# A change to a kernel

A Trainium2 kernel in Tile. Each change is traced through the code before it is run; then its result is given, and at the end why.

## The kernel

This version passes the check below. Parts that the changes do not touch are left out, as marked.

~~~python
from contextlib import ExitStack
import concourse.bass as bass
import concourse.tile as tile
from concourse import mybir
from concourse.masks import make_identity
from concourse._compat import with_exitstack
F32 = mybir.dt.float32
U8 = mybir.dt.uint8
I32 = mybir.dt.int32
AF = mybir.ActivationFunctionType
ALU = mybir.AluOpType
AX = mybir.AxisListType
P = 128
# ... lines 14 to 19 left out
def kernel_body(ctx: ExitStack, tc: tile.TileContext, a: dict, out: bass.AP):
    nc = tc.nc
    x, lat = a["x"], a["ctx_1024"]
    B, S, D = x.shape
    M = lat.shape[1]
    wq, wkv, wo = a["L0_xattn_Wq"], a["L0_xattn_Wkv"], a["L0_xattn_Wo"]
    INNER = wq.shape[1]
    DH = 64
    H = INNER // DH
    NC = D // P
    NI = INNER // P
    NT = S // P
    NK = NT + 1
    KEYS = S + M
    E = a["L0_ffn_router_w"].shape[1]
    RH = a["L0_ffn_routed_w1"].shape[2]
    NS, _, SH = a["L0_ffn_shared_w1"].shape
    NRC = RH // P
    NTT = B * NT
    TB = 512
    NTB = B * S // TB
    TPB = TB // P
    NL = 2 * NTT + E - 1
    const = ctx.enter_context(tc.tile_pool(name="const", bufs=1))
# ... lines 44 to 51 stand in the diff
    cs = [ac.tile([M, D], F32, name=f"c{b}") for b in range(B)]
    wkv_c = wkv.rearrange("(c p) f -> p c f", p=P)
    def load_x(b, g):
        nc.sync.dma_start(
            out=xs[b][:, 4 * g : 4 * g + 4, :],
            in_=x[b, 4 * g * P : (4 * g + 4) * P, :].rearrange("(t p) d -> p t d", p=P),
        )
    with tc.manual_schedule(engines={mybir.EngineType.SP}):
        load_x(0, 0)
        load_x(0, 1)
        for b in range(B):
# ... lines 63 to 67 left out
    nc.scalar.dma_start(out=wkv_sb[:, :, :INNER], in_=wkv_c[:, :, :INNER])
    nc.scalar.dma_start(out=wq_sb, in_=wq.rearrange("(c p) f -> p c f", p=P))
    nc.scalar.dma_start(out=wkv_sb[:, :, INNER:], in_=wkv_c[:, :, INNER:])
    def column(name):
        t = ac.tile([P, NC], F32, name=f"col_{name}")
# ... lines 73 to 75 left out
    def head_column(name):
        t = ac.tile([P, 1], F32, name=f"col_{name}")
# ... lines 78 to 110 left out
    nc.vector.tensor_scalar(out=upto, in0=tileno, scalar1=float(P), scalar2=None, op0=ALU.mult)
    mbias = []
    for b in range(B):
        m32 = ac.tile([P, M // 4], I32, name=f"m32_{b}")
        nc.gpsimd.dma_start(out=m32, in_=a["mask"][b].partition_broadcast(P))
        mb = ac.tile([P, M + KEYS], F32, name=f"mbias{b}")
        nc.gpsimd.memset(mb[:, M:KEYS], 0.0)
        for o in (0, KEYS):
            nc.vector.tensor_scalar(
                out=mb[:, o : o + M], in0=m32.bitcast(U8), scalar1=1.0, scalar2=MASKED,
                op0=ALU.subtract, op1=ALU.mult,
            )
        mbias.append(mb)
    dram = ctx.enter_context(tc.tile_pool(name="dram", bufs=1, space=bass.MemoryType.DRAM))
    sorted_x = dram.tile([(NL + 1) * P, D], F32, name="sorted_x")
    sorted_y = dram.tile([NL * P, D], F32, name="sorted_y")
    def zero_fill():
        for i in range(0, (NL + 1) * P, 4 * P):
            nc.sync.dma_start(
                out=sorted_x[i : i + 4 * P, :].rearrange("(p r) d -> p (r d)", p=P), in_=mbias[0][:, M:KEYS]
            )
    h2T = [keep.tile([P, NC, TB], F32, name=f"h2T{i}") for i in range(NTB)]
    h2 = dram.tile([NTT * P, D], F32, name="h2")
    logits = keep.tile([P, NTT, E], F32, name="logits")
    def power(pool, o, v, tag, op, const_):
        n = o.shape[1]
        t = pool.tile([P, NT], F32, tag=tag, name=tag)[: o.shape[0], :n]
        nc.vector.tensor_scalar(out=t, in0=v, scalar1=const_, scalar2=None, op0=op)
# ... lines 139 to 145 stand in the diff
        sm = at.enter_context(tc.tile_pool(name="sm", bufs=4))
        ps_tp = at.enter_context(tc.tile_pool(name="ps_tp", bufs=2, space=bass.MemoryType.PSUM))
        ps_po = at.enter_context(tc.tile_pool(name="ps_po", bufs=1, space=bass.MemoryType.PSUM))
        NB = 5
        SCW = NB * TB
        MID = 2 * TB
        def stats(v, mv):
            st = sm.tile([P, nc.vector.BN_STATS_DIM], F32, tag="st", name="st")[: v.shape[0], :]
            nc.vector.bn_stats(out=st, in_=v)
            nc.vector.bn_aggr(out=mv, in_=st)
        kc = kvp.tile([P, NI, 2, M], F32, name="kc")
        nc.gpsimd.memset(kc, 0.0)
        vc = kvp.tile([P, NI, 2, DH], F32, name="vc")
# ... lines 159 to 165 stand in the diff
                self.kind = next(gen, None)
            def run(self):
                self.kind = next(self.gen, None)
        def run_one(lanes, kinds):
            for lane in lanes:
                while lane and lane[0].kind is None:
                    lane.pop(0)
                if lane and lane[0].kind in kinds:
                    kind = lane[0].kind
                    lane[0].run()
                    return kind
            return None
        def normalized(b, xhT):
            xt, ct = xs[b], cs[b]
            HT = NT // 2
            yield ANY
            mv = [sm.tile([P, HT, 2], F32, name=f"mv{h}", bufs=2) for h in range(2)]
            r1 = [sm.tile([P, HT], F32, name=f"r1{h}", bufs=2) for h in range(2)]
            r2 = [sm.tile([P, HT], F32, name=f"r2{h}", bufs=2) for h in range(2)]
            def two_stats(h, i):
                stats(xt[:, h * HT + i, :], mv[h][:, i, :])
                yield ANY
                stats(xt[:, h * HT + i + 1, :], mv[h][:, i + 1, :])
            def first(h):
                power(sm, r1[h], mv[h][:, :, 1], "ve", ALU.add, LN_EPS)
            def second(h):
                v2 = sm.tile([P, HT], F32, name="v2", bufs=2)
                nc.vector.tensor_tensor(out=v2, in0=mv[h][:, :, 1], in1=r1[h], op=ALU.mult)
                nc.vector.tensor_tensor(out=v2, in0=v2, in1=r1[h], op=ALU.mult)
                power(sm, r2[h], v2, "ve", ALU.add, LN_EPS)
            yield from two_stats(0, 0)
            yield ANY
            yield from two_stats(0, 2)
            first(0)
            yield ANY
            yield from two_stats(1, 0)
            second(0)
            yield ANY
            yield from two_stats(1, 2)
            first(1)
            mvc = sm.tile([P, 2], F32, name="mvc")[:M, :]
            rc = sm.tile([P, 1], F32, name="rc")[:M, :]
            for h in range(2):
                yield ANY
                nc.vector.tensor_tensor(out=r2[h], in0=r2[h], in1=r1[h], op=ALU.mult)
                if h == 0:
                    second(1)
                for i in range(0, HT, 2):
                    xns = []
                    for t in (i, i + 1):
                        xn = wk.tile([P, D], F32, tag="hn", name="xn", bufs=3)
                        nc.vector.tensor_scalar(
                            out=xn, in0=xt[:, h * HT + t, :], scalar1=mv[h][:, t, 0:1], scalar2=r2[h][:, t : t + 1],
                            op0=ALU.subtract, op1=ALU.mult,
                        )
                        xns.append(xn)
                    yield TP
                    pst = transposes_of("pst")
                    for k, xn in enumerate(xns):
                        for c in range(NC):
                            nc.tensor.transpose(pst[:, 2 * c + k, :], xn[:, c * P : (c + 1) * P], ident)
                    o = (h * HT + i) * P
                    for c in range(NC):
                        nc.scalar.activation(
                            xhT[:, c, o : o + 2 * P], pst[:, 2 * c : 2 * c + 2, :].rearrange("p t k -> p (t k)"),
                            AF.Identity, bias=llb[:, c : c + 1], scale=llw[:, c : c + 1],
                        )
                    yield ANY
                if h == 0:
                    yield HALF
            stats(ct, mvc)
            power(sm, rc, mvc[:, 1:2], "ve", ALU.add, LN_EPS)
            yield ANY
            cn = wk.tile([P, D], F32, tag="hn", name="cn", bufs=3)[:M, :]
            nc.vector.tensor_scalar(
                out=cn, in0=ct, scalar1=mvc[:, 0:1], scalar2=rc, op0=ALU.subtract, op1=ALU.mult
            )
            yield TP
            psc = transposes_of("psc")[:, :NC, :M]
            for c in range(NC):
                nc.tensor.transpose(psc[:, c, :], cn[:, c * P : (c + 1) * P], ident[:M, :M])
            for c in range(NC):
                for o in (S, KEYS):
                    nc.scalar.activation(
                        xhT[:, c, o : o + M], psc[:, c, :], AF.Identity,
                        bias=lxb[:, c : c + 1], scale=lxw[:, c : c + 1],
                    )
        def project(pp, xhT, cols, w, w0):
            for c in range(NC):
                nc.tensor.matmul(
                    pp, xhT[:, c, cols], w[:, c, w0 : w0 + INNER], start=(c == 0), stop=(c == NC - 1)
                )
        def norms(pp):
            n = pp.shape[0]
            sq = wk.tile([P, INNER], F32, tag="sq", name="sq", bufs=1)[:n, :]
            nc.scalar.activation(sq, pp, AF.Square)
            ss = sm.tile([P, H], F32, name="ss")[:n, :]
            nc.vector.tensor_reduce(
                out=ss, in_=sq.rearrange("p (h d) -> p h d", d=DH), axis=AX.X, op=ALU.add
            )
            rn = sm.tile([P, H], F32, name="rn")[:n, :]
            power(sm, rn, ss, "se", ALU.max, L2_EPS * L2_EPS)
# ... lines 268 to 274 stand in the diff
                in1=rn.unsqueeze(2).to_broadcast([n, H, DH]),
                op=ALU.mult,
            )
            return nn
        def transposed(nn):
            n = nn.shape[0]
            pt = transposes_of("pt")[:, :, :n]
# ... lines 282 to 291 stand in the diff
            def normalize():
                for which, t, pp, rn in raw:
                    normed.append((which, t, l2_normed(pp, rn)))
                raw.clear()
            def turn(keep_):
                while len(normed) > keep_:
                    which, t, nn = normed.pop(0)
                    pt = transposed(nn)
                    if t == NT:
                        for r in range(2):
                            rows = slice(r * DH, (r + 1) * DH)
                            nc.vector.tensor_scalar(
                                out=kc[rows, :, r, :], in0=pt[rows, :, :], scalar1=ks[rows, :],
                                scalar2=None, op0=ALU.mult,
                            )
                    elif which == "k":
                        nc.vector.tensor_scalar(
                            out=kT[:, :, t * P : (t + 1) * P], in0=pt, scalar1=ks, scalar2=None, op0=ALU.mult
                        )
                    else:
                        nc.scalar.activation(
                            qT[:, :, t * P : (t + 1) * P], pt, AF.Identity, bias=0.0, scale=qs
                        )
            for t in range(NK):
                cols = slice(t * P, min((t + 1) * P, KEYS))
                n = cols.stop - cols.start
                for which in ("k", "q") if t < NT else ("k",):
                    pp = bank(n)
                    project(pp, xhT, cols, wkv_sb if which == "k" else wq_sb, 0)
# ... lines 321 to 326 stand in the diff
                    nc.scalar.copy(v[:, t, :], pv)
                else:
                    for r in range(2):
                        rows = slice(r * DH, (r + 1) * DH)
                        nc.scalar.copy(
                            vc[rows, :, r, :], pv[rows, :].rearrange("p (j r d) -> p j r d", r=2, d=DH)[:, :, r, :]
                        )
                between(t)
            normalize()
            turn(0)
            return kT, qT, v
        TG = 2
        GW = TG * P
        NG = NT // TG
        def attended(b, g, oT, sums):
            xt = xs[b][:, g * TG : (g + 1) * TG, :]
            both = [P, TG, D]
            yield LITTLE
            ri = sm.tile([P, TG, NI, 2], F32, name="ri", bufs=2)
            nc.vector.reciprocal(ri, sums)
            rw = wk.tile([P, TG, NI, P], F32, tag="rw", name="rw", bufs=1)
            nc.gpsimd.tensor_copy(
                rw.rearrange("p t j (r d) -> p (t j r) d", d=DH),
                ri.rearrange("p t j r -> p (t j r)").unsqueeze(2).to_broadcast([P, TG * H, DH]),
            )
            for i in range(TG):
                yield TP
                rt = transposes_of("rt")
                for j in range(NI):
                    nc.tensor.transpose(rt[:, j, :], rw[:, i, j, :], ident)
                rb = wk.tile([P, NI, P], F32, tag="rb", name="rb", bufs=1)
                nc.scalar.copy(rb, rt)
                dst = oT[:, :, i * P : (i + 1) * P]
                nc.gpsimd.tensor_tensor(out=dst, in0=dst, in1=rb, op=ALU.mult)
            yield PO
            y_ps = ps_po.tile([P, TB], F32, tag="po", name="y_ps")
            for i in range(TG):
                for c in range(NI):
                    nc.tensor.matmul(
                        y_ps[:, i * D : (i + 1) * D], oT[:, c, i * P : (i + 1) * P], wo_sb[:, c, :],
                        start=(c == 0), stop=(c == NI - 1),
                    )
            y = wk.tile(both, F32, tag="y", name="y", bufs=1)
            nc.scalar.copy(y.rearrange("p t d -> p (t d)"), y_ps)
            yield ANY
            mv = sm.tile([P, TG, 2], F32, name="mvo")
            for i in range(TG):
                stats(y[:, i, :], mv[:, i, :])
            r = sm.tile([P, TG], F32, name="ro")
            power(sm, r, mv[:, :, 1], "ve", ALU.add, LN_EPS)
            yield ANY
            for i in range(TG):
                nc.vector.tensor_scalar(
                    out=y[:, i, :], in0=y[:, i, :], scalar1=mv[:, i, 0:1], scalar2=r[:, i : i + 1],
                    op0=ALU.subtract, op1=ALU.mult,
                )
            nc.gpsimd.tensor_tensor(out=y, in0=y, in1=low.unsqueeze(1).to_broadcast(both), op=ALU.mult)
            nc.gpsimd.tensor_tensor(out=y, in0=y, in1=lob.unsqueeze(1).to_broadcast(both), op=ALU.add)
            nc.gpsimd.tensor_tensor(out=xt, in0=xt, in1=y, op=ALU.add)
            yield ANY
            mv2 = sm.tile([P, TG, 2], F32, name="mv2")
            for i in range(TG):
                stats(xt[:, i, :], mv2[:, i, :])
            r2 = sm.tile([P, TG], F32, name="r2b")
            power(sm, r2, mv2[:, :, 1], "ve", ALU.add, LN_EPS)
            yield ANY
            hns = []
            for i in range(TG):
                t = g * TG + i
                hn = wk.tile([P, D], F32, tag="hn", name="hn", bufs=3)
                nc.vector.tensor_scalar(
                    out=hn, in0=xt[:, i, :], scalar1=mv2[:, i, 0:1], scalar2=r2[:, i : i + 1],
                    op0=ALU.subtract, op1=ALU.mult,
                )
                nc.sync.dma_start(out=h2[(b * NT + t) * P : (b * NT + t + 1) * P, :], in_=hn)
                hns.append(hn)
            yield TP
            ph = transposes_of("ph")
            for i, hn in enumerate(hns):
                for c in range(NC):
                    nc.tensor.transpose(ph[:, 2 * c + i, :], hn[:, c * P : (c + 1) * P], ident)
            g0 = b * NT + g * TG
            t0 = g0 % TPB
            hT = h2T[g0 // TPB][:, :, t0 * P : t0 * P + GW]
            nc.scalar.copy(hT, ph.rearrange("p (c t) k -> p c (t k)", c=NC))
            if g % 2 == 0:
                return
            yield TP
            pr = transposes_of("pr")
            for i in range(2 * TG):
                for c in range(NC):
                    nc.tensor.matmul(
                        pr[:, 0, i * E : (i + 1) * E], h2T[g0 // TPB][:, c, i * P : (i + 1) * P], rw_sb[:, c, :],
                        start=(c == 0), stop=(c == NC - 1),
                    )
            nc.vector.tensor_copy(
                logits[:, g0 - TG : g0 + TG, :].rearrange("p t e -> p (t e)"), pr[:, 0, : 2 * TG * E]
            )
        def attention(b, kT, qT, v, ps_sc, lanes):
            steps = [(g, j, i) for g in range(NG) for j in range(NI) for i in range(TG)]
            state = {}
            def scores(u, half):
                g, j, i = steps[u]
                t = g * TG + i
                q = qT[:, j, t * P : (t + 1) * P]
                if half == 0:
                    state["sc", u] = ps_sc.tile([P, SCW], F32, tag="sc", name="sc")
                sc = state["sc", u]
                for r in range(2):
                    rows = slice(r * DH, (r + 1) * DH)
# ... lines 437 to 445 left out
            def probs(u):
                g, j, i = steps[u]
                sc = state.pop(("sc", u))
                if i == 0 and j == 0:
                    state["sums", g] = sm.tile([P, TG, NI, 2], F32, name="sums", bufs=3)
# ... lines 451 to 463 left out
            def transpose_probs(u, r):
                g, j, i = steps[u]
                both = state["p", u]
                if r == 0 and i == 0:
                    state["pT", g, j] = big.tile([P, 2 * NT + 1, GW], F32, tag="big", name="pT")
                pT = state["pT", g, j]
                cols = slice(i * P, (i + 1) * P)
                p = both[:, r * (KEYS + M) : r * (KEYS + M) + S]
                for k in range(2):
                    tp = transposes_of("tp")
                    for c in range(4):
                        nc.tensor.transpose(tp[:, c, :], p[:, (4 * k + c) * P : (4 * k + c + 1) * P], ident)
                    dst = pT[:, r * NT + 4 * k : r * NT + 4 * k + 4, cols]
                    if r == 1:
                        nc.scalar.copy(dst, tp)
                    else:
                        nc.vector.tensor_copy(dst, tp)
            def transpose_context(u):
                g, j, i = steps[u]
                tp = transposes_of("tp")
                nc.tensor.transpose(tp[:, 0, :], state.pop(("p", u))[:, S : S + 2 * M], ident)
                nc.vector.tensor_copy(state["pT", g, j][:, 2 * NT, i * P : (i + 1) * P], tp[:, 0, :])
            def weighted(g, j, c):
                if c == 0:
                    state["po"] = ps_po.tile([P, TB], F32, tag="po", name="po")[:, :GW]
                po = state["po"]
                pT = state["pT", g, j]
                if c == NT:
                    nc.tensor.matmul(
                        po, vc[:, j, :, :].rearrange("p r d -> p (r d)"), pT[:, 2 * NT, :], start=False, stop=True
                    )
                else:
                    for r in range(2):
                        h = 2 * j + r
                        nc.tensor.matmul(
                            po[r * DH : (r + 1) * DH, :], v[:, c, h * DH : (h + 1) * DH],
                            pT[:, r * NT + c, :], start=(c == 0), stop=False,
                        )
                if c == NK - 1:
                    if j == 0:
                        state["oT"] = wk.tile([P, NI, GW], F32, tag="oT", name="oT")
# ... lines 505 to 596 stand in the diff
        def choose():
            score = logits
            nc.vector.tensor_scalar(
                out=score, in0=score, scalar1=-1.0, scalar2=87.0, op0=ALU.mult, op1=ALU.min
            )
            nc.scalar.activation(score, score, AF.Exp)
            nc.vector.tensor_scalar(out=score, in0=score, scalar1=1.0, scalar2=None, op0=ALU.add)
            nc.vector.reciprocal(score, score)
            sel = small(every, "sel", tag="t0")
            nc.vector.tensor_tensor(
                out=sel, in0=score, in1=ebias.unsqueeze(1).to_broadcast(every), op=ALU.add
            )
            best = small([P, NTT], "best")
            hot = [small(every, f"hot{k}") for k in range(2)]
            for k in range(2):
# ... lines 612 to 615 left out
                nc.vector.tensor_tensor(
                    out=hot[k], in0=hot[k], in1=revidx.unsqueeze(1).to_broadcast(every), op=ALU.mult
# ... lines 618 to 622 left out
                if k == 0:
                    nc.vector.scalar_tensor_tensor(
                        out=sel, in0=hot[0], scalar=-BIG, in1=sel, op0=ALU.mult, op1=ALU.add
                    )
            both = small(every, "both", tag="t1")
            nc.vector.tensor_tensor(out=both, in0=hot[0], in1=hot[1], op=ALU.add)
            return score, hot, both
        def place(score, hot, both):
# ... lines 631 to 653 left out
            tiles = small([P, E], "tiles")
# ... lines 655 to 665 left out
            past = small([1, NL, E], "past")
            nc.vector.tensor_tensor(
                out=past, in0=ends[:1, :].unsqueeze(1).to_broadcast([1, NL, E]),
                in1=tileno[:1, :].unsqueeze(2).to_broadcast([1, NL, E]), op=ALU.is_le,
            )
            expert = small([1, NL], "expert")
            nc.vector.tensor_reduce(out=expert, in_=past, axis=AX.X, op=ALU.add)
            nc.vector.tensor_scalar(
                out=expert, in0=expert, scalar1=float(E - 1), scalar2=None, op0=ALU.min
            )
            expert_i = small([1, NL], "expert_i", I32)
            nc.vector.tensor_copy(expert_i, expert)
            first = small([P, E], "first")
            nc.vector.tensor_tensor(out=first, in0=ends, in1=tiles, op=ALU.subtract)
            nc.vector.tensor_scalar(out=first, in0=first, scalar1=float(P), scalar2=None, op0=ALU.mult)
            row_ = small(every, "row_")
            nc.vector.tensor_tensor(out=row_, in0=cum, in1=before, op=ALU.add)
            nc.vector.tensor_tensor(out=row_, in0=row_, in1=total, op=ALU.subtract)
            nc.vector.tensor_tensor(
                out=row_, in0=row_, in1=first.unsqueeze(1).to_broadcast(every), op=ALU.add
            )
            rows, gate = [], []
            for k in range(2):
                picked = small(every, "picked", tag="t1")
                nc.vector.tensor_tensor(out=picked, in0=hot[k], in1=row_, op=ALU.mult)
                r = small([P, NTT], f"rows{k}")
                nc.vector.tensor_reduce(out=r, in_=picked, axis=AX.X, op=ALU.add)
                ri = small([P, NTT], f"rows_i{k}", I32)
                nc.vector.tensor_copy(ri, r)
                rows.append(ri)
            for k in range(2):
                nc.vector.tensor_tensor(out=hot[k], in0=hot[k], in1=score, op=ALU.mult)
                gt = small([P, NTT], f"gate{k}")
# ... lines 699 to 723 stand in the diff
                        po, gT[:, f, i * P : (i + 1) * P], sw3[:, f, :],
                        start=(f == 0), stop=(f == SH // P - 1),
# ... lines 726 to 736 stand in the diff
                        in_=hg, in_offset=None,
                    ).ins
                    for other in made:
                        tc.declare_no_dep(ins, other, reason="rows of different tokens or choices")
                    made.append(ins)
            return made
        def routed(expert_i, scattered):
            xT, hid, gTs, es = {}, {}, {}, {}
            def enter(j):
                xr = xp.tile([P, D], F32, name="xr")
                ins = nc.sync.dma_start(out=xr, in_=sorted_x[j * P : (j + 1) * P, :]).ins
                for other in scattered:
                    tc.add_manual_dep(ins, other.name, landed, reason="any of them may write its rows")
                pt = ps_t.tile([P, NC, P], F32, tag="pt", name="ptx")
                for c in range(NC):
                    nc.tensor.transpose(pt[:, c, :], xr[:, c * P : (c + 1) * P], ident)
                xT[j] = xp.tile([P, NC, P], F32, name="xT")
                nc.scalar.copy(xT[j], pt)
            def first(j):
                if j % 8 == 0:
                    n = min(8, NL - j)
                    _, vals = nc.values_load_multi_w_load_instructions(
                        expert_i[:1, j : j + n], engines=[mybir.EngineType.PE], min_val=0, max_val=E - 1,
                        skip_runtime_bounds_check_because="a count of at most E ends, cut at E - 1",
                    )
                    for i in range(n):
                        es[j + i] = vals[i]
                ph = ps_h.tile([P, 2, RH], F32, tag=f"ph{j % 2}", name="phr")
                w = rw12.rearrange("p c e i f -> p c (e i f)")
                for c in range(NC):
                    nc.tensor.matmul(
                        ph.rearrange("p i f -> p (i f)"), xT[j][:, c, :],
                        w[:, c, bass.ds(es[j] * (2 * RH), 2 * RH)],
                        start=(c == 0), stop=(c == NC - 1),
                    )
                sl = xp.tile([P, RH], F32, name="slr")
                nc.scalar.activation(sl, ph[:, 0, :], AF.Silu)
                hid[j] = xp.tile([P, RH], F32, name="hid")
                nc.vector.tensor_tensor(out=hid[j], in0=ph[:, 1, :], in1=sl, op=ALU.mult)
            def turn(j):
                pt = ps_t.tile([P, NRC, P], F32, tag="pt", name="ptg")
                for f in range(NRC):
                    nc.tensor.transpose(pt[:, f, :], hid[j][:, f * P : (f + 1) * P], ident)
                gTs[j] = xp.tile([P, NRC, P], F32, name="gTr")
                nc.vector.tensor_copy(gTs[j], pt)
            def second(j):
                po = ps_o.tile([P, D], F32, tag="po", name="por")
                w = rw3.rearrange("p c e d -> p c (e d)")
                for f in range(NRC):
                    nc.tensor.matmul(
                        po, gTs[j][:, f, :], w[:, f, bass.ds(es[j] * D, D)],
                        start=(f == 0), stop=(f == NRC - 1),
                    )
                y = yp.tile([P, D], F32, name="y")
                nc.scalar.copy(y, po)
                nc.sync.dma_start(out=sorted_y[j * P : (j + 1) * P, :], in_=y)
            for j in range(-2, NL + 1):
                if 0 <= j + 2 < NL:
                    enter(j + 2)
                if 0 <= j + 1 < NL:
                    first(j + 1)
                if 0 <= j < NL:
                    turn(j)
                if 0 <= j - 1 < NL:
                    second(j - 1)
# ... lines 802 to 808 stand in the diff
                )
                nc.vector.scalar_tensor_tensor(
                    out=xt, in0=y, scalar=gate[k][:, g : g + 1], in1=xt, op0=ALU.mult, op1=ALU.add
                )
        def store(g):
# ... lines 814 to 836 stand in the diff
    "L0_xattn_Wq", "L0_xattn_Wkv", "L0_xattn_q_scale", "L0_xattn_k_scale", "L0_xattn_Wo",
    "L0_xattn_ln_o_w", "L0_xattn_ln_o_b",
    "L0_ffn_router_w", "L0_ffn_expert_bias",
    "L0_ffn_shared_w1", "L0_ffn_shared_w2", "L0_ffn_shared_w3",
    "L0_ffn_routed_w1", "L0_ffn_routed_w2", "L0_ffn_routed_w3",
]
def kernel(**inputs):
    import numpy as _np
# ... lines 845 to 858 left out
    args["mask"] = args.pop("mask_BxS2_bk0")
# ... lines 860 to 864 left out
~~~

## The check

Each version is built for the chip and then run in the instruction-level simulator with its race detector on. The run must end, and the outputs must be finite and agree with the reference within bounds. A version can fail by a data race, a semaphore race, a deadlock, NaN or inf, wrong values, a read of memory that it has not written, or a refusal by the build. The simulator fills memory that was never written with NaN and refuses most reads of bytes that still belong to an earlier tile. Tile gives a tile its slot at its first write; tiles of one tag take their slots in the order in which the code first writes them, while other ready work may be reordered; a deadlock over slots is found when the kernel is built. The race detector takes semaphore waits and drains, with what follows from them, as order. Queue order serves between TensorE's matmuls and transposes, except in the row-tile case below; on another engine it does not order a compute instruction's write after an earlier compute instruction's read, whatever the distance. It also counts as data races, when nothing orders them, two engines on one PSUM bank and 32-partition quadrant, reads included; two matmuls from different row tiles of one tiling mode into one bank and quadrant; and two Pool instructions in which different Q7 cores both read or both write the same 16 partitions, the cores being counted from each operand's start partition. A wait on an engine's compute instruction covers its earlier compute instructions. Most reads of SBUF or PSUM bytes last written under another tensor's name are refused, padding included.

## Change 1, to the kernel above

~~~diff
--- before.py
+++ after.py
@@ -44,8 +44,10 @@
     keep = ctx.enter_context(tc.tile_pool(name="keep", bufs=1))
     at = ExitStack()
     ac = at.enter_context(tc.tile_pool(name="ac", bufs=1))
-    wkv_sb = ac.tile([P, NC, 2 * INNER], F32, name="wkv_sb")
-    wq_sb = ac.tile([P, NC, INNER], F32, name="wq_sb")
+    pj = ExitStack()
+    pw = pj.enter_context(tc.tile_pool(name="pw", bufs=1, side="right"))
+    wkv_sb = pw.tile([P, NC, 2 * INNER], F32, name="wkv_sb")
+    wq_sb = pw.tile([P, NC, INNER], F32, name="wq_sb")
     wo_sb = ac.tile([P, NI, D], F32, name="wo_sb")
     rw_sb = const.tile([P, NC, E], F32, name="rw_sb")
     xs = [keep.tile([P, NT, D], F32, name=f"x{b}") for b in range(B)]
@@ -139,7 +141,6 @@
         nc.gpsimd.tensor_tensor(out=o, in0=t, in1=neghalf[: o.shape[0], :n], op=ALU.pow)
     with at:
         kvp = at.enter_context(tc.tile_pool(name="kvp", bufs=1))
-        xp_ = at.enter_context(tc.tile_pool(name="xp_", bufs=1))
         big = at.enter_context(tc.tile_pool(name="big", bufs=2))
         prob = at.enter_context(tc.tile_pool(name="prob", bufs=2))
         wk = at.enter_context(tc.tile_pool(name="wk", bufs=2))
@@ -159,7 +160,7 @@
         nc.gpsimd.memset(vc, 0.0)
         def transposes_of(n):
             return ps_tp.tile([P, 4, P], F32, tag="tp", name=n)
-        ANY, LITTLE, TP, PO, HALF = "any", "little", "tp", "po", "half"
+        ANY, LITTLE, TP, PO, HALF, SHARED = "any", "little", "tp", "po", "half", "shared"
         class Pieces:
             def __init__(self, gen):
                 self.gen = gen
@@ -268,7 +269,7 @@
             return rn
         def l2_normed(pp, rn):
             n = pp.shape[0]
-            nn = wk.tile([P, INNER], F32, tag="nn", name="nn", bufs=3)[:n, :]
+            nn = pw.tile([P, INNER], F32, tag="nn", name="nn", bufs=3)[:n, :]
             nc.vector.tensor_tensor(
                 out=nn.rearrange("p (h d) -> p h d", d=DH),
                 in0=pp.rearrange("p (h d) -> p h d", d=DH),
@@ -282,10 +283,10 @@
             for c in range(NI):
                 nc.tensor.transpose(pt[:, c, :], nn[:, c * P : (c + 1) * P], ident[:n, :n])
             return pt
-        def projections(xhT, ps_pp, between):
+        def projections(xhT, ps_pp, between, before_v):
             kT = kvp.tile([P, NI, S], F32, name="kT")
             qT = kvp.tile([P, NI, S], F32, name="qT")
-            v = kvp.tile([P, NT, INNER], F32, name="v")
+            v = None
             def bank(n):
                 return ps_pp.tile([P, INNER], F32, tag="pp", name="pp")[:n, :]
             raw, normed = [], []
@@ -321,6 +322,10 @@
                     normalize()
                     raw.append((which, t, pp, norms(pp)))
                     turn(1)
+                    if v is None:
+                        before_v(which)
+                if v is None:
+                    v = kvp.tile([P, NT, INNER], F32, name="v")
                 pv = bank(P)
                 project(pv, xhT, slice(t * P, (t + 1) * P), wkv_sb, INNER)
                 if t < NT:
@@ -505,92 +510,138 @@
                     nc.vector.tensor_copy(state["oT"][:, j, :], po)
                     del state["pT", g, j]
             n = len(steps)
+            def values(u):
+                g, j = divmod(u // TG - 1, NI)
+                half = (NK + 1) // 2
+                for c in range(0, half) if u % TG == 0 else range(half, NK):
+                    weighted(g, j, c)
+                if u % TG == TG - 1 and j == NI - 1:
+                    lanes[0].append(Pieces(attended(b, g, state.pop("oT"), state.pop(("sums", g)))))
             scores(0, 0)
             scores(0, 1)
             probs(0)
-            for u in range(n + TG):
-                if u < n:
-                    transpose_probs(u, 0)
+            for u in range(n):
+                transpose_probs(u, 0)
                 if u + 1 < n:
                     scores(u + 1, 0)
                     scores(u + 1, 1)
                 done = run_one(lanes[:1], (ANY, LITTLE, TP) if u % TG else (ANY, LITTLE, TP, PO))
                 if done not in (TP, PO):
-                    run_one(lanes[1:], (TP,))
-                if u < n:
-                    transpose_probs(u, 1)
+                    run_one(lanes[1:2], (TP,))
+                transpose_probs(u, 1)
                 if u + 1 < n:
                     probs(u + 1)
-                w = u // TG - 1
-                if w >= 0:
-                    g, j = divmod(w, NI)
-                    half = (NK + 1) // 2
-                    for c in range(0, half) if u % TG == 0 else range(half, NK):
-                        weighted(g, j, c)
-                run_one(lanes[:1], (LITTLE,)) or run_one(lanes[1:], (ANY, HALF))
-                if u < n:
-                    transpose_context(u)
-                if w >= 0 and u % TG == TG - 1 and j == NI - 1:
-                    lanes[0].append(Pieces(attended(b, g, state.pop("oT"), state.pop(("sums", g)))))
+                if u >= TG:
+                    values(u)
+                run_one(lanes[:1], (LITTLE,)) or run_one(lanes[1:2], (ANY, HALF))
+                transpose_context(u)
                 if u == 2 * NI * TG and b == 0:
                     zero_fill()
-        every_kind = (ANY, LITTLE, TP, PO, HALF)
+            def rest():
+                yield PO
+                for u in range(n, n + TG):
+                    values(u)
+                    yield HALF
+            lanes[0].insert(0, Pieces(rest()))
+        every_kind = (ANY, LITTLE, TP, PO, HALF, SHARED)
         ordered = {
             mybir.EngineType.PE, mybir.EngineType.DVE, mybir.EngineType.Activation,
             mybir.EngineType.Pool, mybir.EngineType.SP,
         }
+        def expert(tb, half, gT):
+            rows = slice(half * GW, (half + 1) * GW)
+            for f in range(SH // P):
+                yield SHARED
+                ph = ps_sh.tile([P, 2, GW], F32, tag="ph", name="ph", bufs=3)
+                for i in range(2):
+                    for c in range(NC):
+                        nc.tensor.matmul(
+                            ph[:, i, :], sw12[:, c, i, f * P : (f + 1) * P], h2T[tb][:, c, rows],
+                            start=(c == 0), stop=(c == NC - 1),
+                        )
+                sl = wk.tile([P, INNER], F32, tag="sq", name="sl", bufs=1)[:, :GW]
+                nc.scalar.activation(sl, ph[:, 0, :], AF.Silu)
+                nc.vector.tensor_tensor(out=gT[:, f, :], in0=ph[:, 1, :], in1=sl, op=ALU.mult)
+            for i in range(TG):
+                yield SHARED
+                po = ps_sh.tile([P, D], F32, tag="po2", name="po2", bufs=2)
+                for f in range(SH // P):
+                    nc.tensor.matmul(
+                        po, gT[:, f, i * P : (i + 1) * P], sw3[:, f, :],
+                        start=(f == 0), stop=(f == SH // P - 1),
+                    )
+                g = tb * TPB + half * TG + i
+                xt = xs[g // NT][:, g % NT, :]
+                nc.vector.tensor_tensor(out=xt, in0=po, in1=xt, op=ALU.add)
         with tc.manual_schedule(engines=ordered):
-            lanes = [[], []]
+            lanes = [[], [], []]
             for b in range(B):
                 if b == 0:
-                    xhT = xp_.tile([P, NC, KEYS + M], F32, name="xhT")
+                    xhT = pw.tile([P, NC, KEYS + M], F32, name="xhT")
                     norm = Pieces(normalized(0, xhT))
                     while norm.kind != HALF:
                         norm.run()
                     lanes[1].append(norm)
-                with tc.tile_pool(name="ps_pp", bufs=NB, space=bass.MemoryType.PSUM) as ps_pp:
+                with tc.tile_pool(name="ps_pp", bufs=NB, space=bass.MemoryType.PSUM, reuse_waits="tile") as ps_pp:
                     def between(t):
-                        for _ in range(4 if b == 0 else 1):
-                            run_one(lanes, every_kind)
-                    kT, qT, v = projections(xhT, ps_pp, between)
-                while run_one(lanes[1:], every_kind):
+                        for _ in range(4 if b == 0 else 2):
+                            run_one(lanes[:2], every_kind)
+                    def before_v(which):
+                        for _ in range(0 if b == 0 else 1 if which == "k" else 2):
+                            run_one(lanes[:1], every_kind)
+                    kT, qT, v = projections(xhT, ps_pp, between, before_v)
+                while run_one(lanes[1:2], every_kind):
                     pass
                 if b + 1 < B:
-                    xhT = xp_.tile([P, NC, KEYS + M], F32, name="xhT")
+                    xhT = pw.tile([P, NC, KEYS + M], F32, name="xhT")
                     lanes[1].append(Pieces(normalized(b + 1, xhT)))
-                with tc.tile_pool(name="ps_sc", bufs=1, space=bass.MemoryType.PSUM) as ps_sc:
+                else:
+                    pj.close()
+                    sw = ctx.enter_context(tc.tile_pool(name="sw", bufs=1, side="right", reuse_waits="tile"))
+                    sw12 = sw.tile([P, NC, 2, SH], F32, name="sw12")
+                    sw3 = sw.tile([P, SH // P, D], F32, name="sw3")
+                    for i, n in enumerate(("w1", "w2")):
+                        for c in range(NC):
+                            nc.sync.dma_start(
+                                out=sw12[:, c, i, :], in_=a[f"L0_ffn_shared_{n}"][0, c * P : (c + 1) * P, :]
+                            )
+                    nc.sync.dma_start(out=sw3, in_=a["L0_ffn_shared_w3"][0].rearrange("(c p) f -> p c f", p=P))
+                with tc.tile_pool(name="ps_sc", bufs=1, space=bass.MemoryType.PSUM, reuse_waits="tile") as ps_sc:
                     attention(b, kT, qT, v, ps_sc, lanes)
-                while run_one(lanes if b == B - 1 else lanes[1:], every_kind):
+                while run_one(lanes[1:2], every_kind):
+                    pass
+            with tc.tile_pool(name="ps_sh", bufs=1, space=bass.MemoryType.PSUM, reuse_waits="tile") as ps_sh:
+                for half in range(2):
+                    gT = prob.tile([P, 2 * KEYS], F32, tag="p", name="gT_")[:, : SH // P * GW]
+                    lanes[2].append(Pieces(expert(0, half, gT.rearrange("p (f t) -> p f t", t=GW))))
+                while run_one(lanes[:1], every_kind):
+                    run_one(lanes[2:], every_kind)
+                while run_one(lanes[2:], every_kind):
                     pass
     with ExitStack() as ff:
-        wr = ff.enter_context(tc.tile_pool(name="wr", bufs=1))
-        hp = ff.enter_context(tc.tile_pool(name="hp", bufs=1))
-        rp = ff.enter_context(tc.tile_pool(name="rp", bufs=1))
-        xp = ff.enter_context(tc.tile_pool(name="xp", bufs=3))
-        yp = ff.enter_context(tc.tile_pool(name="yp", bufs=3))
-        ps_h = ff.enter_context(tc.tile_pool(name="ps_h", bufs=2, space=bass.MemoryType.PSUM))
-        ps_o = ff.enter_context(tc.tile_pool(name="ps_o", bufs=2, space=bass.MemoryType.PSUM))
-        ps_t = ff.enter_context(tc.tile_pool(name="ps_t", bufs=2, space=bass.MemoryType.PSUM))
-        sw12 = wr.tile([P, NC, 2, SH], F32, name="sw12")
-        sw3 = wr.tile([P, SH // P, D], F32, name="sw3")
-        for i, n in enumerate(("w1", "w2")):
-            for c in range(NC):
-                nc.sync.dma_start(out=sw12[:, c, i, :], in_=a[f"L0_ffn_shared_{n}"][0, c * P : (c + 1) * P, :])
-        nc.sync.dma_start(out=sw3, in_=a["L0_ffn_shared_w3"][0].rearrange("(c p) f -> p c f", p=P))
+        wr = ff.enter_context(tc.tile_pool(name="wr", bufs=1, reuse_waits="tile"))
+        hp = ff.enter_context(tc.tile_pool(name="hp", bufs=1, reuse_waits="tile"))
+        rp = ff.enter_context(tc.tile_pool(name="rp", bufs=1, reuse_waits="tile"))
+        xp = ff.enter_context(tc.tile_pool(name="xp", bufs=3, reuse_waits="tile"))
+        yp = ff.enter_context(tc.tile_pool(name="yp", bufs=3, reuse_waits="tile"))
+        ps_h = ff.enter_context(tc.tile_pool(name="ps_h", bufs=2, space=bass.MemoryType.PSUM, reuse_waits="tile"))
+        ps_o = ff.enter_context(tc.tile_pool(name="ps_o", bufs=2, space=bass.MemoryType.PSUM, reuse_waits="tile"))
+        ps_t = ff.enter_context(tc.tile_pool(name="ps_t", bufs=2, space=bass.MemoryType.PSUM, reuse_waits="tile"))
         rw12 = wr.tile([P, NC, E, 2, RH], F32, name="rw12")
         rw3 = wr.tile([P, NRC, E, D], F32, name="rw3")
-        for e0 in range(0, E, E // 2):
-            es = slice(e0, e0 + E // 2)
+        def load_experts(half):
+            es = slice(half * E // 2, (half + 1) * E // 2)
             for c in range(NC):
                 rows = slice(c * P, (c + 1) * P)
                 for i, n in enumerate(("w1", "w2")):
-                    nc.scalar.dma_start(
+                    nc.sync.dma_start(
                         out=rw12[:, c, es, i, :], in_=a[f"L0_ffn_routed_{n}"][es, rows, :].rearrange("e p f -> p e f")
                     )
-                nc.scalar.dma_start(
+                nc.sync.dma_start(
                     out=rw3[:, c, es, :], in_=a["L0_ffn_routed_w3"][es, rows, :].rearrange("e p f -> p e f")
                 )
         every = [P, NTT, E]
+        HB = TB // 2
         landed = mybir.DependencyInfo(mybir.DependencyClass.Sync, mybir.DependencyReason.DATA)
         def small(shape, name, dtype=F32, tag=""):
             return rp.tile(shape, dtype, name=name, tag=tag or name)
@@ -699,25 +750,23 @@
                 nc.vector.tensor_reduce(out=gt, in_=hot[k], axis=AX.X, op=ALU.add)
                 gate.append(gt)
             return expert_i, rows, gate
-        def shared_hidden(tb):
-            gT = hp.tile([P, SH // P, TB], F32, name="gT")
+        def shared_hidden(tb, half):
+            gT = hp.tile([P, SH // P, HB], F32, name="gT")
             for f in range(SH // P):
-                ph = []
+                ph = ps_h.tile([P, 2, HB], F32, tag=f"ph{f % 2}", name="ph")
                 for i in range(2):
-                    pi = ps_h.tile([P, TB], F32, tag=f"ph{i}", name=f"ph{i}")
                     for c in range(NC):
                         nc.tensor.matmul(
-                            pi, sw12[:, c, i, f * P : (f + 1) * P], h2T[tb][:, c, :],
-                            start=(c == 0), stop=(c == NC - 1),
+                            ph[:, i, :], sw12[:, c, i, f * P : (f + 1) * P],
+                            h2T[tb][:, c, half * HB : (half + 1) * HB], start=(c == 0), stop=(c == NC - 1),
                         )
-                    ph.append(pi)
-                sl = yp.tile([P, TB], F32, name="sl", bufs=2)
-                nc.scalar.activation(sl, ph[0], AF.Silu)
-                nc.vector.tensor_tensor(out=gT[:, f, :], in0=ph[1], in1=sl, op=ALU.mult)
+                sl = yp.tile([P, HB], F32, name="sl", bufs=2)
+                nc.scalar.activation(sl, ph[:, 0, :], AF.Silu)
+                nc.vector.tensor_tensor(out=gT[:, f, :], in0=ph[:, 1, :], in1=sl, op=ALU.mult)
             return gT
-        def shared_out(tb, gT):
-            for i in range(TPB):
-                g = tb * TPB + i
+        def shared_out(tb, half, gT):
+            for i in range(HB // P):
+                g = tb * TPB + half * HB // P + i
                 po = ps_o.tile([P, D], F32, tag="po", name="po2")
                 for f in range(SH // P):
                     nc.tensor.matmul(
@@ -726,11 +775,16 @@
                     )
                 xt = xs[g // NT][:, g % NT, :]
                 nc.vector.tensor_tensor(out=xt, in0=po, in1=xt, op=ALU.add)
-        def scatter(rows):
+        def load_tokens():
+            hgs = []
+            for g in range(NTT):
+                hgs.append(yp.tile([P, D], F32, tag="yg", name="hg", bufs=12))
+                nc.sync.dma_start(out=hgs[g], in_=h2[g * P : (g + 1) * P, :])
+            return hgs
+        def scatter(hgs, rows):
             made = []
             for g in range(NTT):
-                hg = yp.tile([P, D], F32, tag="yg", name="hg")
-                nc.sync.dma_start(out=hg, in_=h2[g * P : (g + 1) * P, :])
+                hg = hgs[g]
                 for k in range(2):
                     ins = nc.gpsimd.indirect_dma_start(
                         out=sorted_x[:, :], out_offset=bass.IndirectOffsetOnAxis(ap=rows[k][:, g : g + 1], axis=0),
@@ -802,7 +856,7 @@
         def gather(rows, gate, g):
             xt = xs[g // NT][:, g % NT, :]
             for k in range(2):
-                y = yp.tile([P, D], F32, name="yg")
+                y = yp.tile([P, D], F32, tag="yg", name="yg", bufs=12)
                 nc.gpsimd.indirect_dma_start(
                     out=y, out_offset=None, in_=sorted_y[:, :],
                     in_offset=bass.IndirectOffsetOnAxis(ap=rows[k][:, g : g + 1], axis=0),
@@ -814,23 +868,29 @@
             nc.sync.dma_start(
                 out=out[g // NT, (g % NT) * P : (g % NT + 1) * P, :], in_=xs[g // NT][:, g % NT, :]
             )
-        with tc.manual_schedule(engines={mybir.EngineType.PE}):
+        with tc.manual_schedule(engines={mybir.EngineType.PE, mybir.EngineType.SP}):
+            load_experts(0)
+            hgs = load_tokens()
+            load_experts(1)
             marks = choose()
-            gT = shared_hidden(0)
+            gT = shared_hidden(1, 0)
             expert_i, rows, gate = place(*marks)
-            scattered = scatter(rows)
-            shared_out(0, gT)
-            for tb in range(1, NTB // 2):
-                shared_out(tb, shared_hidden(tb))
+            scattered = scatter(hgs, rows)
+            shared_out(1, 0, gT)
+            shared_out(1, 1, shared_hidden(1, 1))
+            for tb in range(2, NTB - 1):
+                for half in range(2):
+                    shared_out(tb, half, shared_hidden(tb, half))
             routed(expert_i, scattered)
+            last = NTB - 1
             for g in range(NTT):
                 gather(rows, gate, g)
-            for g in range(NTT // 2):
+            for g in range(last * TPB):
                 store(g)
-            for tb in range(NTB // 2, NTB):
-                shared_out(tb, shared_hidden(tb))
-                for i in range(TPB):
-                    store(tb * TPB + i)
+            for half in range(2):
+                shared_out(last, half, shared_hidden(last, half))
+                for i in range(HB // P):
+                    store(last * TPB + half * HB // P + i)
 _INS = [
     "x", "ctx_1024", "mask_BxS2_bk0",
     "L0_xattn_ln_x_w", "L0_xattn_ln_x_b", "L0_xattn_ln_l_w", "L0_xattn_ln_l_b",
~~~

### Trace

1. The diff, hunk by hunk.
 - `wkv_sb` and `wq_sb` move from `ac` to a right-side pool `pw`. Pool `xp_` goes, and `xhT` and `nn` join `pw`.
 - Kind `SHARED` is new.
 - `projections` gets `before_v`, and `v` is allocated after the first q/k.
 - In `attention`, `values(u)` now runs before the second `run_one`, and so does the append of `attended`. The last two value steps become `rest()`.
 - `expert` is new, using `ps_sh` tags `ph` (3) and `po2` (2), `prob` tag `p` and `wk` tag `sq`.
 - The driver gets three lanes, `pj.close()`, pool `sw` and `reuse_waits="tile"`.
 - The FFN part works on half blocks of 256 tokens, moves the weight and token loads to SP, and uses 12 buffers for `yg`.
 - SP becomes a manual engine at the end.

2. Sizes. `ph.rearrange("p (c t) k -> p c (t k)", c=NC)` on 4 blocks with TG = 2 gives NC = 2, D = 256. `pt` of 4 blocks copied into `kT[:, :, ...]` gives NI = 4. Two loops of four chunks give NT = 8, so HT = 4, NG = 4 and n = 32 steps. The context slice `S : S + 2 * M` fills one 128-wide transpose, so M = 64 and KEYS = 1088.

3. Can `pj.close()` free bytes still needed? `nn` and `xhT` are used only in `projections` and `normalized`. Both have been issued for the last b, since `while run_one(lanes[1:2], every_kind)` drains that lane. `attended` reads `wo_sb`, which stays in `ac`. Nothing later names a `pw` tile.

4. Does new `v` overwrite the old while `rest()` still needs it? For b = 1, `before_v("k")` gives one run and `before_v("q")` two. If `rest` is at the front, run 1 does `values(32)`, run 2 does `values(33)`, and run 3 ends the generator. All three come before `v = kvp.tile(...)`. The `po` group spans runs 1 and 2, with no other lane-0 piece between them. `y_ps` never lives across a yield, so inserting `rest` in front is harmless.

5. PSUM in `ps_sh`: `ph` is [2, 256] fp32 = 2 KiB, 3 banks. `po2` takes 2, `ps_tp` 2 and `ps_po` 1: 8 in all. The two groups in one `ph` bank run one after the other. The second start clears bits but not data, as the Trainium skill's PSUM page states, so half 0 survives. The DVE product takes one PSUM operand plus `sl` in SBUF, which is legal. It also waits on `sl`, hence on the ACT read.

6. The append of `attended` moved ahead of `run_one(lanes[:1], (LITTLE,)) or run_one(lanes[1:2], (ANY, HALF))`. Does this change the phase between lane 0 and lane 1 for the shared tag `hn`, `bufs=3`? Both `xn` in `normalized` and `hn` in `attended` are held in pairs over a `yield TP`. The schedule for b = 0, with `normalized(1)` in lane 1, must be run by hand.

7. Lane 1 runs, numbered from 0:
 - 0 to 7 are statistics.
 - 8 makes xns (TP next), 9 transposes.
 - 10 makes xns, 11 transposes.
 - 12 goes to HALF, and 13 to ANY.
 - 14 makes xns, 15 transposes.
 - 16 makes xns, 17 transposes.

 Lane 0 pieces are LITTLE, TP, TP, PO, ANY (stats), ANY (adds), ANY (stats2), ANY (makes two `hn`), TP (transposes `ph`).

8. New schedule.
 - u = 0..8: lane 1 runs 0..8, one each.
 - u = 9: the first call runs 9. `values(9)` has 9//2-1 = 3, so j = 3, and appends `attended(0)`. The LITTLE piece runs at once and lane 1 is skipped.
 - u = 10: lane 0 TP; lane 1 run 10.
 - u = 11: lane 0 TP. Lane 1 sits at TP and is not allowed.
 - u = 12: lane 0 PO.
 - u = 13: lane 0 stats; lane 1 runs 11 and 12.
 - u = 14: adds; run 13.
 - u = 15: stats2; run 14 makes X1, X2.
 - u = 16: lane 0 makes H1, H2. Then `run_one(lanes[1:2], (TP,))` is run 15, transposing X1, X2. The second call is run 16, making Y1, Y2.
 - u = 17: lane 0 TP transposes H1, H2.

9. Slots for `hn` in that order: X1, X2, H1 take the three. H2 waits for X1. Is that already stuck? PE must pass `transpose_probs(16, 0)` and `scores(17)` to reach run 15. The DVE copies of the former precede H2, and `probs(16)` was issued earlier, so PE gets through and frees X1 and X2. H2 and Y1 obtain their slots.

10. Y2 needs the slot of H1. H1 is released only after its DMA and its transposes in the lane-0 TP piece of u = 17. On PE, what stands before those? First `transpose_probs(16, 1)`, `values(16)` and `transpose_context(16)`, then both `tp` tiles of `transpose_probs(17, 0)` and `scores(18)`. On DVE, Y2 was issued before the `nc.vector.tensor_copy` of `transpose_context(16)`. Pool `ps_tp` has `bufs=2`: the context tile takes A, chunk k = 0 takes B, and k = 1 needs A. A is released by the context copy, which is behind Y2 on DVE. So PE waits for A, A for DVE, DVE's Y2 for H1, and H1 for PE. The cycle is closed.

11. Can reordering open it? `ordered` contains PE and DVE, and the block is `manual_schedule(engines=ordered)`, so both keep the written order. `hn` is written by DVE in both generators. No other slot exists, as every allocation of the tag says `bufs=3`.

12. Check the model on the previous version. The append came last in u = 9, so lane 1 did run 10 there and runs 11 and 12 at u = 10.
 - 13 came at u = 11, 14 at 12, and 15 and 16 at 13, where PO was refused on odd u.
 - 17 and 18 came at 15, 19 at 16, and 20 at 17.
 - Lane 0 made its `hn` at u = 18, after lane 1 was empty.

 The old phase never held four, which agrees with its passing.

13. The rest, briefly. `gT_` needs SH//P·256 columns out of 2176. SH is not printed, and 1024 would fit. Coverage of shared blocks is 0, 1, 2..NTB-2 and last, each once. `hgs` needs NTT tiles from 12 slots: for NTT = 16, loads 13 onward wait for scatters while SP holds `load_experts(1)` behind them. The scatters need `place`, whose inputs are SBUF logits and no expert weights, so SP is not in a cycle there.

14. Weighing. The overlap at u = 16 and 17 of the first attention is fixed by Python order and independent of timing. It comes before every later place. A cycle over slots is met while the kernel is built. Forecast: deadlock, with the small doubt that left-out lines alter the PE or DVE order.

Verdict before the run: it deadlocks (chance of passing: 8 in 100).

### Result

The version deadlocked.

~~~text
DeadlockException: Deadlock detected!
Tile xn_1662 (needed by I-1663, InstTensorScalarPtr from kernel.py::218) is waiting for a slot of tag 'hn' of pool 'wk' (bufs=3); all of that tag's slots are held by hn_1617, hn_1620, xn_1660.
Tile tp_1685 (needed by I-1686, InstMatmult from kernel.py::480) is waiting for a slot of tag 'tp' (without tag= or offset=, a tile's tag is its name) of pool 'ps_tp' (bufs=2); all of that tag's slots are held by tp_1664, tp_1679.
If the tiles on a line above must be live at the same time, raise bufs= for their tag or give some of them another tag.
  line 921, in kernel: with _tile.TileContext(nc) as tc:
~~~

## Trying a fix

Step 10 found this: `xn_1662` is its Y2, `hn_1617` and `hn_1620` H1 and H2, `xn_1660` Y1; `tp_1685` waits behind `tp_1664` and `tp_1679`. The early append inside `values(u)` set the phase. Appending after the second `run_one` restores step 12's order without more SBUF.

~~~diff
--- before.py
+++ after.py
@@ -516,5 +516,7 @@
                 for c in range(0, half) if u % TG == 0 else range(half, NK):
                     weighted(g, j, c)
-                if u % TG == TG - 1 and j == NI - 1:
+            def finish(u):
+                g, j = divmod(u // TG - 1, NI)
+                if u >= TG and u % TG == TG - 1 and j == NI - 1:
                     lanes[0].append(Pieces(attended(b, g, state.pop("oT"), state.pop(("sums", g)))))
             scores(0, 0)
@@ -536,4 +538,5 @@
                 run_one(lanes[:1], (LITTLE,)) or run_one(lanes[1:2], (ANY, HALF))
                 transpose_context(u)
+                finish(u)
                 if u == 2 * NI * TG and b == 0:
                     zero_fill()
@@ -542,4 +545,5 @@
                 for u in range(n, n + TG):
                     values(u)
+                    finish(u)
                     yield HALF
             lanes[0].insert(0, Pieces(rest()))
~~~

At u = 9 lane 1 again makes its pair, and it is empty before `attended(0)` makes its `hn` pair at u = 18, so three slots suffice. `rest()` still appends the last group before its yield. The guard `u >= TG` keeps u = 1 from appending. No tile grows. The main risk is a second fault, hidden so far, in the new `sw`, `ps_sh` or FFN parts, whose instructions the build had not yet ordered. Chance of passing: 77 in 100.

The patched version passed the check.

The pass confirms that the late append removes the slot cycle and that the later parts hid no second fault that this check finds; the patched version was not run on a chip. It cures the fault. It gives up only the earlier start of `attended` that the change had brought in; lanes, pools and FFN rework stay. `hn` still has three slots, so safety rests on the lanes' phase. The three hunks were tested only together.

## Why change 1 failed

The rule comes from the message and the stated check: tiles of one tag share its slots, and a slot comes free only when the tile's accesses are done. With written order kept on PE and DVE, a write that waits for a slot must not stand, on its own engine, ahead of work on which the freeing of that slot depends, be it directly or through another engine. A later place in the code on another engine is no harm by itself: in step 9 H2 waits for X1, whose transposes are written after it, and gets its slot. Before the change the late append protected these lines: lane 1 was empty before `attended(0)` made its `hn` pair.

On a chip. The build stops while the instructions are being ordered, so no program exists and nothing reaches a chip.

The trace in hindsight. The forecast was right, and by the real cause. One remark in step 1 is false, and one can mislead. The token loads (`hg`) were already issued with `nc.sync.dma_start`, as were the shared weights; only the expert weights moved from `nc.scalar` to `nc.sync`. That `values(u)` now runs before the second `run_one` is no move of the `weighted` calls in it, which already stood there; only the append moved ahead of it. The forecast rests on neither remark. Steps 8 to 10 decided it and hold. Step 12's old phase also recounts, and the pass with the append put back late agrees with it. Step 13 assumed SH and NTT, which are not printed as numbers, and steps 8 to 11 passed over left-out lines of `probs` and `scores`. The result settles that those lines do not open the cycle. The patched version keeps the code that step 13 examined, so its pass shows no deadlock there.

To carry over. When a change moves a generator's append or run call relative to another lane, replay both lanes step by step and count the live tiles of each tag they share, then follow which engine must free the oldest one.
